# Reordering of the prologue steps on the tensor and scalar engines: turn, routing, first norm and graph head for the first groups

A Trainium2 kernel in raw Bass, reviewed for correctness before it was run.

## The reference

~~~python
import numpy as np
import jax
import jax.numpy as jnp
def _softmax(x, axis=-1):
    return jax.nn.softmax(x, axis=axis)
def _gelu(x):
    return jax.nn.gelu(x, approximate=True)
def _silu(x):
    return jax.nn.silu(x)
def _sigmoid(x):
    return jax.nn.sigmoid(x)
def _layernorm(x, axis=-1, eps=1e-05):
    m = jnp.mean(x, axis=axis, keepdims=True)
    v = jnp.var(x, axis=axis, keepdims=True)
    return (x - m) / jnp.sqrt(v + eps)
def _scatter_add(tgt, idx, src, axis=0):
    return tgt.at[idx].add(src)
def _segment_sum(src, seg, n):
    return jax.ops.segment_sum(src, seg, n)
kernel_name = 'mk_adj_ffn_d1_adj_r2_aa1d55'
def setup_inputs(seed: int=0):
    np.random.seed(seed)
    _w = jnp.asarray
    def _rec_inputs():
        import jax
        import jax.numpy as jnp
        _gk = jax.random.key(seed)
        x = -0.0002928 + 1 * jax.random.normal(jax.random.fold_in(_gk, 1), (64, 128, 128), jnp.float32)
        _a = jax.random.bernoulli(jax.random.fold_in(_gk, 2), 0.015625, (128, 128))
        _a = jnp.logical_or(_a, jnp.swapaxes(_a, -1, -2))
        _a = jnp.logical_or(_a, jnp.eye(128, dtype=bool))
        _af = _a.astype(jnp.float32)
        _af = _af * jax.random.uniform(jax.random.fold_in(_gk, 3), (128, 128), jnp.float32, 0.05, 1)
        adj = _af
        return (x, adj)
    x, adj = _rec_inputs()
    def _L0_gnn_setup():
        import jax, jax.numpy as jnp
        import numpy as np
        N = 2048
        NFEAT, NHID, NCLASS = (128, 256, 128)
        B = 4
        def _slconv(x, adj, S, W):
            support = jnp.einsum('bnf,fh->bnh', x, W)
            weighting = adj * S
            return jnp.einsum('nm,bmh->bnh', weighting, support)
        key = jax.random.key(seed)
        ks = jax.random.split(key, 6)
        x = jax.random.normal(ks[0], (B, N, NFEAT), dtype=jnp.float32)
        adj = jax.random.uniform(ks[1], (N, N), dtype=jnp.float32)
        S = jnp.ones((N, N), dtype=jnp.float32)
        W1 = jax.random.normal(ks[2], (NFEAT, NHID), dtype=jnp.float32) / np.sqrt(NFEAT)
        W2 = jax.random.normal(ks[3], (NHID, 2 * NHID), dtype=jnp.float32) / np.sqrt(NHID)
        W3 = jax.random.normal(ks[4], (2 * NHID, NCLASS), dtype=jnp.float32) / np.sqrt(2 * NHID)
        return {'x': x, 'adj': adj, 'S': S, 'W1': W1, 'W2': W2, 'W3': W3}
    _L0_gnn_all = _L0_gnn_setup()
    _L0_gnn_in = {k: v for k, v in _L0_gnn_all.items() if k in ('W1', 'W2', 'W3')}
    del _L0_gnn_all
    def _L0_ffn_setup():
        import jax, jax.numpy as jnp
        import numpy as np
        NUM_EXPERTS = 8
        TOP_K = 2
        B, S, D = (8, 4096, 128)
        def _moe(tokens, router_w, w1, b1, w2, b2):
            N = tokens.shape[0]
            E = router_w.shape[0]
            logits = tokens.astype(jnp.float32) @ router_w.astype(jnp.float32).T
            probs = jax.nn.softmax(logits, axis=-1)
            rw, re = jax.lax.top_k(probs, TOP_K)
            if TOP_K > 1:
                rw = rw / jnp.maximum(rw.sum(-1, keepdims=True), 1e-12)
            rw = rw.astype(tokens.dtype)
            combine = jnp.zeros((N, E), tokens.dtype).at[jnp.arange(N)[:, None], re].set(rw)
            out = tokens
            for e in range(E):
                h = jax.nn.gelu(tokens @ w1[e] + b1[e], approximate=False)
                y = h @ w2[e] + b2[e]
                out = out + combine[:, e:e + 1] * y
            return out
        key = jax.random.key(seed)
        ks = jax.random.split(key, 4)
        scale = 1.0 / np.sqrt(D).astype(np.float32)
        return {'input_embeddings': jax.random.normal(ks[0], (B, S, D), jnp.float32), 'router_w': jax.random.normal(ks[1], (NUM_EXPERTS, D), jnp.float32) * scale, 'w1': jax.random.normal(ks[2], (NUM_EXPERTS, D, D), jnp.float32) * scale, 'b1': jnp.zeros((NUM_EXPERTS, D), jnp.float32), 'w2': jax.random.normal(ks[3], (NUM_EXPERTS, D, D), jnp.float32) * scale, 'b2': jnp.zeros((NUM_EXPERTS, D), jnp.float32)}
    _L0_ffn_all = _L0_ffn_setup()
    _L0_ffn_in = {k: v for k, v in _L0_ffn_all.items() if k in ('router_w', 'w1', 'b1', 'w2', 'b2')}
    del _L0_ffn_all
    return {'x': x, 'adj': adj, 'L0_gnn_W1': _L0_gnn_in['W1'], 'L0_gnn_W2': _L0_gnn_in['W2'], 'L0_gnn_W3': _L0_gnn_in['W3'], 'L0_ffn_router_w': _L0_ffn_in['router_w'], 'L0_ffn_w1': _L0_ffn_in['w1'], 'L0_ffn_b1': _L0_ffn_in['b1'], 'L0_ffn_w2': _L0_ffn_in['w2'], 'L0_ffn_b2': _L0_ffn_in['b2']}
def reference(x, adj, L0_gnn_W1, L0_gnn_W2, L0_gnn_W3, L0_ffn_router_w, L0_ffn_w1, L0_ffn_b1, L0_ffn_w2, L0_ffn_b2):
    import jax
    import jax.numpy as jnp
    def _L0_gnn_ref(x, adj, S, W1, W2, W3):
        import jax, jax.numpy as jnp
        import numpy as np
        N = 2048
        NFEAT, NHID, NCLASS = (128, 256, 128)
        B = 4
        def _slconv(x, adj, S, W):
            support = jnp.einsum('bnf,fh->bnh', x, W)
            weighting = adj * S
            return jnp.einsum('nm,bmh->bnh', weighting, support)
        h = jax.nn.relu(_slconv(x, adj, S, W1))
        h = jax.nn.relu(_slconv(h, adj, S, W2))
        return _slconv(h, adj, S, W3)
    def _L0_ffn_ref(input_embeddings, router_w, w1, b1, w2, b2):
        import jax, jax.numpy as jnp
        import numpy as np
        NUM_EXPERTS = 8
        TOP_K = 2
        B, S, D = (8, 4096, 128)
        def _moe(tokens, router_w, w1, b1, w2, b2):
            N = tokens.shape[0]
            E = router_w.shape[0]
            logits = tokens.astype(jnp.float32) @ router_w.astype(jnp.float32).T
            probs = jax.nn.softmax(logits, axis=-1)
            rw, re = jax.lax.top_k(probs, TOP_K)
            if TOP_K > 1:
                rw = rw / jnp.maximum(rw.sum(-1, keepdims=True), 1e-12)
            rw = rw.astype(tokens.dtype)
            combine = jnp.zeros((N, E), tokens.dtype).at[jnp.arange(N)[:, None], re].set(rw)
            out = tokens
            for e in range(E):
                h = jax.nn.gelu(tokens @ w1[e] + b1[e], approximate=False)
                y = h @ w2[e] + b2[e]
                out = out + combine[:, e:e + 1] * y
            return out
        b, s, d = input_embeddings.shape
        tokens = input_embeddings.reshape(b * s, d)
        return _moe(tokens, router_w, w1, b1, w2, b2).reshape(b, s, d)
    x = x + _L0_gnn_ref(_layernorm(x, axis=-1), adj, adj, L0_gnn_W1, L0_gnn_W2, L0_gnn_W3)
    x = x + _L0_ffn_ref(_layernorm(x, axis=-1), L0_ffn_router_w, L0_ffn_w1, L0_ffn_b1, L0_ffn_w2, L0_ffn_b2)
    return x
_drawn_inputs = setup_inputs
def setup_inputs(seed=0):
    import zlib
    import numpy as np
    out = dict(_drawn_inputs(seed))
    spreads = {'L0_ffn_b1': (0.0, 0.464), 'L0_ffn_b2': (0.0, 0.333)}
    factors = {}
    for name, (base, spread) in spreads.items():
        noise = np.random.default_rng([zlib.crc32(name.encode()), seed]).standard_normal(out[name].shape)
        drawn = base * np.exp(spread * noise) if base else spread * noise
        out[name] = jnp.asarray(drawn.astype(out[name].dtype))
    for name, factor in factors.items():
        out[name] = (out[name] * factor).astype(out[name].dtype)
    return out
~~~

## The kernel before

This version passed the check below.

Parts that the change does not touch are left out, as marked.

~~~python
import concourse.bass as bass
from concourse import mybir
from concourse.alu_op_type import AluOpType as ALU
from contextlib import ExitStack
def gnn_moe_kernel(
    nc: bass.Bass,
    x: bass.AP,
    adj_t: bass.AP,
    gnn_w1: bass.AP,
    gnn_w2: bass.AP,
    gnn_w3: bass.AP,
    router_t: bass.AP,
    ffn_w1: bass.AP,
    ffn_b1_t: bass.AP,
    ffn_w2: bass.AP,
    ffn_b2: bass.AP,
    out: bass.AP,
):
    f32 = mybir.dt.float32
    f32r = mybir.dt.float32r
    u32 = mybir.dt.uint32
    ACT = mybir.ActivationFunctionType
    AX = mybir.AxisListType.X
    GROUPS, P, GF = x.shape
    F = gnn_w1.shape[0]
    B = GF // F
    T = B * P
# ... lines 28 to 31 left out
    E = ffn_w1.shape[1]
    TOP = 2
    BANK = 512
    BN = 6
    EPS = 1e-5
    GUARD = 1e-12
    DONE = 16
    GATED_BUFS = 4
    POOL_LOWS = (4, 5)
    PARTS = 4
    LOOP_FROM, LOOP_TO = 4, GROUPS - 2
    ctx = ExitStack()
    with ctx:
        def sb(name, shape, dt=f32):
            return ctx.enter_context(nc.sbuf_tensor(name, shape, dt))
        def pb(name):
            return ctx.enter_context(nc.psum_tensor(name, [P, BANK], f32))
        def sem(name):
            return ctx.enter_context(nc.semaphore(name))
# ... lines 51 to 125 left out
        ct_dram = nc.dram_tensor("ct_dram", [GROUPS, E, T], f32, kind="Internal").ap()
# ... lines 127 to 129 left out
        route_ps = pb("route_ps")
        hid_ps = [pb(f"hid_ps{i}") for i in range(2)]
        yt_ps = pb("yt_ps")
        early_ps = yt_ps
        graph_loaded = sem("graph_loaded")
        w1_loaded = sem("w1_loaded")
# ... lines 136 to 207 left out
        SOFTMAX_LINKS = 13
        def run_steps(eng, step):
            everything = dict(graph=True, next_group=True, load_ahead=True, select=True, experts=True)
            step(0, 0, **{**everything, "select": False, "experts": False})
            step(1, 1, **{**everything, "experts": False})
            step(2, 0, **everything)
# ... lines 214 to 218 left out
            step(LOOP_TO + 1, 1, **{**everything, "load_ahead": False, "next_group": False})
            step(GROUPS, 0, graph=False, next_group=False, load_ahead=False, select=True, experts=True)
            step(GROUPS + 1, 1, graph=False, next_group=False, load_ahead=False, select=False, experts=True)
        def lows_before(m, e):
            return m * (E - len(POOL_LOWS)) + sum(i not in POOL_LOWS for i in range(e + 1))
        def turns_late(s):
            return isinstance(s, int) and s < 3
        def ah_ahead(s):
            return isinstance(s, int) and 0 < s < 3
        def landed(group, parity, dmas=1):
            return (group - parity) * (DONE * dmas // 2) + DONE * dmas
        block = ctx.enter_context(nc.Block())
        @block.sync
        def _(sp):
# ... lines 233 to 247 left out
            sp.dma_start(b2_parts[last_rows, :].bitcast(f32), b2_lo[last_rows, :].bitcast(f32)).then_inc(b2_stacked, DONE)
            def step(s, parity, graph, next_group, load_ahead, select, experts):
                c, m = s - 1, s - 2
                if load_ahead:
                    x_from = x[bass.ds(s + 2, 1)].rearrange("o p (b f) -> (o p) b f", b=B)
                    sp.wait_ge(x1_done, s + 1)
                    sp.dma_start(x_sb[parity][:], x_from).then_inc(x_loaded[parity], DONE)
                if select:
                    ct_to = ct_dram[bass.ds(c, 1)].rearrange("o e t -> (o e) t")
                    gate_from = (ct_dram[bass.ds(c, 1)].rearrange("o e t -> o (e t)").partition_broadcast(P)
                                 .rearrange("p o (h e t) -> p (o h) e t", h=2, e=E // 2))
                    if not (isinstance(s, int) and s < 3):
                        sp.wait_ge(yt_ready, c - 1)
                    sp.wait_ge(ct_ready, c + 1)
# ... lines 262 to 274 left out
        def _(pool):
# ... lines 276 to 292 left out
            def first_scales(group):
# ... lines 294 to 297 left out
                nc.gpsimd.tensor_tensor(offset1[:], neg_mean[:], rstd1[:], ALU.mult).then_inc(offset1_done, 1)
            def step(s, parity, graph, next_group, load_ahead, select, experts):
                if select:
                    pool.wait_ge(shifted_done, s)
                    nc.gpsimd.tensor_tensor(exps[:].rearrange("p b e -> p (b e)"), euler[:],
                                            shifted[:].rearrange("p b e -> p (b e)"), ALU.pow).then_inc(exps_done, 1)
                if experts and (graph or select):
                    for e in POOL_LOWS:
                        pool.wait_ge(gated_hi_ready, (s - 2) * E + e + 1)
# ... lines 307 to 321 left out
        def _(dve):
# ... lines 323 to 341 left out
            def gate_expert(m, parity, e, final=False):
                dve.wait_ge(hid_ready, m * E + e + 1)
                if e % (E // 2) == 0:
                    dve.wait_ge(gate_loaded[parity][e // (E // 2)], landed(m, parity))
                if e >= GATED_BUFS and final:
                    dve.wait_ge(final_down, e - GATED_BUFS + 1)
                elif e >= GATED_BUFS:
# ... lines 349 to 361 left out
            def select_experts(c):
# ... lines 363 to 390 left out
                link(nc.vector.tensor_tensor(weighed[:], chosen[:], pair_w[:].unsqueeze(3).to_broadcast([P, B, TOP, E]),
                                             ALU.mult))
                if not (isinstance(c, int) and c == 0):
                    dve.wait_ge(ct_product, c)
                link(nc.vector.tensor_tensor(combine[:, :, 0, :], weighed[:, :, 0, :], weighed[:, :, 1, :], ALU.add))
# ... lines 396 to 407 left out
                round_off(xt_lo[parity][:], turn_ps[:], xt_hi[parity][:], xt_hi_ready, group + 1, xt_lo_ready)
            def second_norm(s):
                normalise(x1, moments2, rstd2, rstd2_done, xhat2, xhat2_done, s)
            def write_out(m, parity):
                dve.wait_ge(y_product, m + 1)
                dve.wait_ge(base_done, m + 1)
                if not (isinstance(m, int) and m < 2):
                    dve.wait_ge(out_stored[parity], (m - parity) * (DONE // 2))
                nc.vector.tensor_tensor(out_sb[parity][:].rearrange("p b f -> p (b f)"), turn_ps[:],
                                        base[parity][:].rearrange("p b f -> p (b f)"), ALU.add).then_inc(out_ready, 1)
            def step(s, parity, graph, next_group, load_ahead, select, experts):
                c, m = s - 1, s - 2
                if graph:
                    if not ah_ahead(s):
                        ah_low(s)
                    if turns_late(s):
                        if select:
                            second_norm(c)
                            first_moments(s + 1, 1 - parity)
                            turned_low(c, 1 - parity)
                            shift_logits(c)
                        if s == 1:
                            head_low(2, early_ps)
                        if experts:
                            gate_expert(m, parity, 0)
                            gate_expert(m, parity, 1)
                            gate_low(m, 0)
                    else:
                        gate_expert(m, parity, 0)
                        gate_expert(m, parity, 1)
                        turned_low(c, 1 - parity)
                        gate_low(m, 0)
                        shift_logits(c)
                    if experts:
                        gate_expert(m, parity, 2)
                        gate_low(m, 1)
                    if experts:
                        for e in (3, 4):
                            gate_expert(m, parity, e)
                            gate_low(m, e - 1)
                        gate_expert(m, parity, 5)
                    if select:
                        select_experts(c)
                    if experts:
                        gate_expert(m, parity, 6)
                    if not experts:
                        ah_low(s + 1)
                    dve.wait_ge(as3_product, s + 1)
                    if not (isinstance(s, int) and s == 0):
                        dve.wait_ge(base_done, s)
                    nc.vector.tensor_tensor(x1[:].rearrange("p b f -> p (b f)"), chain_ps[:],
                                            x_sb[parity][:].rearrange("p b f -> p (b f)"), ALU.add).then_inc(x1_done, 1)
                    dve.wait_ge(x1_done, s + 1)
                    norm_moments(x1, stats2, moments2, moments2_done)
                    if experts:
                        gate_expert(m, parity, 7)
                    if next_group and experts:
                        head_low(s + 1, chain_ps)
                    if not next_group:
                        second_norm(s)
                    if experts:
                        gate_low(m, 6)
                        gate_low(m, 7)
                    if next_group and experts:
                        second_norm(s)
                        if load_ahead:
                            first_moments(s + 2, parity)
                    elif not next_group:
                        turned_low(s, parity)
                elif select:
                    shift_logits(c)
                    gate_expert(m, parity, 0)
                    for e in range(1, 4):
                        gate_expert(m, parity, e)
                        gate_low(m, e - 1)
                    select_experts(c)
                    gate_low(m, 3)
                    for e in range(4, E):
                        gate_expert(m, parity, e)
                    gate_low(m, 6)
                    gate_low(m, 7)
                else:
                    for e in range(E):
                        gate_expert(m, parity, e, final=True)
                if experts:
                    write_out(m, parity)
            def split(raw, hi, lo, hi_done, lo_done):
                nc.vector.tensor_copy(hi[:], raw[:]).then_inc(hi_done, 1)
                round_off(lo[:], raw[:], hi[:], hi_done, 1, lo_done)
            dve.wait_ge(graph_loaded, DONE)
            nc.vector.tensor_tensor(a_t[:], adj_sb[:], adj_sb[:], ALU.mult).then_inc(a_ready, 1)
            first_moments(0, 0)
            dve.wait_ge(w1_loaded, DONE)
            split(w1_raw, w1_hi, w1_lo, w1_split_hi, w1_split)
            normalise(x_sb[0], moments1, rstd1, rstd1_done, xhat1, xhat1_done, 0)
            first_moments(1, 1)
            dve.wait_ge(w2_loaded, DONE)
            split(w2_raw, w2_hi, w2_lo, w2_split_hi, w2_split)
            dve.wait_ge(b2_loaded, (PARTS - 1) * DONE)
            split(b2_raw, b2_parts, b2_lo, b2_split_hi, b2_split)
            head_low(0, chain_ps)
            dve.wait_ge(up_loaded, DONE)
            nc.vector.tensor_copy(up_hi[:], up_raw[:])
            dve.wait_ge(down_loaded, DONE)
            nc.vector.tensor_copy(down_hi[:], down_raw[:]).then_inc(ffn_split_hi, 1)
            dve.wait_ge(ffn_split_hi, 1)
            nc.vector.tensor_tensor(up_lo[:], up_raw[:], up_hi[:].bitcast(f32), ALU.subtract)
            nc.vector.tensor_tensor(down_lo[:], down_raw[:], down_hi[:].bitcast(f32), ALU.subtract).then_inc(ffn_split, 1)
            head_low(1, early_ps)
            dve.wait_ge(consts_ready, 1)
            run_steps(dve, step)
        @block.scalar
        def _(act):
            def expert_hidden(m, e):
                act.wait_ge(hid_product, m * E + e + 1)
                nc.scalar.activation(hid[e][:], hid_ps[e % 2][:], ACT.Gelu,
                                     bias=b1_sb[:, e:e + 1]).then_inc(hid_ready, 1)
            def expert_high(m, e):
                act.wait_ge(gated_ready, m * E + e + 1)
                nc.scalar.activation(gated_hi[e][:], gated[e % GATED_BUFS][:], ACT.Copy).then_inc(gated_hi_ready, 1)
            def graph_head(group, bank):
                act.wait_ge(ax_product, group + 1)
                nc.scalar.activation(ax_hi[:], bank[:], ACT.Copy).then_inc(ax_hi_ready, 1)
            def graph_hidden1(group, k, banks):
                act.wait_ge(h1_product, group * 2 + k + 1)
                nc.scalar.activation(h1[:, 2 * k:2 * k + 2, :].rearrange("p b h -> p (b h)"), banks[k][:],
                                     ACT.Relu).then_inc(h1_ready, 1)
            def ah_high(group):
                for k in range(C1):
                    act.wait_ge(ah_product, group * C1 + k + 1)
                    nc.scalar.activation(ah_hi[:, k, :], pair_ps[k][:], ACT.Copy).then_inc(ah_hi_ready, 1)
            def turned_high(group, parity):
                act.wait_ge(xt_product, group + 1)
                nc.scalar.activation(xt[:], turn_ps[:], ACT.Copy).then_inc(xt_ready, 1)
                nc.scalar.activation(xt_hi[parity][:], turn_ps[:], ACT.Copy).then_inc(xt_hi_ready, 1)
            def first_norm(group, parity, half):
                act.wait_ge(offset1_done, group)
                for b in (2 * half, 2 * half + 1):
                    last = nc.scalar.activation(xhat1[:, b, :], x_sb[parity][:, b, :], ACT.Identity,
                                                bias=offset1[:, b:b + 1], scale=rstd1[:, b:b + 1])
                if half == 1:
                    last.then_inc(xhat1_done, 1)
            def combine_out(c):
                act.wait_ge(ct_product, c + 1)
                if not (isinstance(c, int) and c == 0):
                    act.wait_ge(ct_stored, c * DONE)
                nc.scalar.activation(ct_sb[:], route_ps[0:E, :], ACT.Copy)
                nc.scalar.activation(ct_parts[:], route_ps[0:PARTS * E, :], ACT.Copy).then_inc(ct_ready, 1)
            def step(s, parity, graph, next_group, load_ahead, select, experts):
                c, m = s - 1, s - 2
                if graph:
                    if not ah_ahead(s):
                        ah_high(s)
                    if isinstance(s, int) and s == 0:
                        graph_hidden1(1, 0, hid_ps)
                        graph_hidden1(1, 1, hid_ps)
                    if experts:
                        expert_hidden(m, 0)
                        expert_hidden(m, 1)
                    if not turns_late(s):
                        turned_high(c, 1 - parity)
                        expert_high(m, 0)
                    for j in range(C2):
                        act.wait_ge(h2_product, s * C2 + j + 1)
                        nc.scalar.activation(h2_t[:, j, :], pair_ps[j % 2][:], ACT.Relu).then_inc(h2_ready, 1)
                        if j == 0 and select and turns_late(s):
                            turned_high(c, 1 - parity)
                        if select and not experts:
                            if j == 1:
                                first_norm(2, 0, 0)
                                first_norm(2, 0, 1)
                            if j == 2:
                                graph_head(2, early_ps)
                        if experts:
                            if j == 0:
                                expert_hidden(m, 2)
                            expert_hidden(m, j + 3)
                            if j == 1 and turns_late(s):
                                expert_high(m, 0)
                                expert_high(m, 1)
                            if j > 0 or not turns_late(s):
                                expert_high(m, j + 1)
                            if next_group and j in (1, 2):
                                first_norm(s + 1, 1 - parity, j - 1)
                    if select and not experts:
                        graph_hidden1(2, 0, hid_ps)
                        graph_hidden1(2, 1, hid_ps)
                    act.wait_ge(s3_product, s + 1)
                    nc.scalar.activation(s3[:].rearrange("p b f -> p (b f)"), chain_ps[:], ACT.Copy).then_inc(s3_ready, 1)
                    if not experts:
                        ah_high(s + 1)
                    if experts:
                        expert_hidden(m, 7)
                        expert_high(m, 5)
                    if select:
                        combine_out(c)
                    if next_group and experts:
                        graph_head(s + 1, chain_ps)
                    if experts:
                        expert_high(m, 6)
                    if experts:
                        expert_high(m, 7)
                    if not next_group:
                        turned_high(s, parity)
                elif select:
                    for e in range(5):
                        expert_hidden(m, e)
                    expert_high(m, 0)
                    expert_hidden(m, 5)
                    expert_high(m, 1)
                    expert_hidden(m, 6)
                    expert_high(m, 2)
                    expert_hidden(m, 7)
                    expert_high(m, 3)
                    expert_hidden(m + 1, 0)
                    expert_hidden(m + 1, 1)
                    combine_out(c)
                    for e in range(4, E):
                        expert_high(m, e)
                    for e in range(2, 6):
                        expert_hidden(m + 1, e)
                else:
                    for e in range(6, E):
                        expert_hidden(m, e)
                if experts and (graph or select):
                    act.wait_ge(down_done, m + 1)
                    nc.scalar.activation(yt_sb[:], yt_ps[:], ACT.Copy).then_inc(yt_ready, 1)
                if next_group and experts:
                    graph_hidden1(s + 1, 0, pair_ps)
                    graph_hidden1(s + 1, 1, pair_ps)
            graph_head(0, chain_ps)
            first_norm(1, 1, 0)
            first_norm(1, 1, 1)
            graph_hidden1(0, 0, pair_ps)
            graph_hidden1(0, 1, pair_ps)
            graph_head(1, early_ps)
            act.wait_ge(b1_loaded, DONE)
            run_steps(act, step)
        @block.tensor
        def _(pe):
            def three_passes(dst, w_hi, w_lo, v_hi, v_lo, start, stop):
                nc.tensor.matmul(dst, w_hi, v_hi, start=start, stop=False)
                nc.tensor.matmul(dst, w_hi, v_lo, start=False, stop=False)
                return nc.tensor.matmul(dst, w_lo, v_hi, start=False, stop=stop)
            def expert_up(m, parity, e, first_waits=False):
                if e == 0:
                    pe.wait_ge(xt_lo_ready, m + 1)
                if e >= 2 or first_waits:
                    pe.wait_ge(hid_ready, m * E + e - 1)
                three_passes(hid_ps[e % 2][:], up_hi[:, e, :], up_lo[:, e, :], xt_hi[parity][:], xt_lo[parity][:],
                             True, True).then_inc(hid_product, 1)
            def expert_down(m, e):
                if e in POOL_LOWS:
                    pe.wait_ge(gated_lo_pool_ready, m * len(POOL_LOWS) + POOL_LOWS.index(e) + 1)
                else:
                    pe.wait_ge(gated_lo_ready, lows_before(m, e))
                last = three_passes(yt_ps[:], down_hi[:, e, :], down_lo[:, e, :], gated_hi[e][:], gated_lo[e][:],
                                    False, e == E - 1)
                if e == E - 1:
                    last.then_inc(down_done, 1)
            def graph_ax(group, bank):
                pe.wait_ge(xhat1_done, group + 1)
                if not (isinstance(group, int) and group < 3):
                    pe.wait_ge(x1_done, group)
                for b in range(B):
                    last = nc.tensor.matmul(bank[:, b * P:(b + 1) * P], xhat1[:, b, :], a_t[:], start=True, stop=True)
                last.then_inc(ax_product, 1)
            def graph_hidden1(group, k, banks):
                if k == 0:
                    pe.wait_ge(ax_lo_ready, group + 1)
                for b in (2 * k, 2 * k + 1):
                    dst = banks[k][:, (b % 2) * H1:(b % 2 + 1) * H1]
                    hi, lo = ax_hi[:, b * P:(b + 1) * P], ax_lo[:, b * P:(b + 1) * P]
                    nc.tensor.matmul(dst, hi, w1_hi[:], start=True, stop=False)
                    nc.tensor.matmul(dst, hi, w1_lo[:], start=False, stop=False)
                    last = nc.tensor.matmul(dst, lo, w1_hi[:], start=False, stop=True)
                last.then_inc(h1_product, 1)
            def graph_ah(group):
                pe.wait_ge(h1_ready, group * 2 + 1)
                for k in range(C1):
                    for b in range(B):
                        if k == 0 and b == 2:
                            pe.wait_ge(h1_ready, group * 2 + 2)
                        last = nc.tensor.matmul(pair_ps[k][:, b * P:(b + 1) * P], h1[:, b, k * P:(k + 1) * P], a_t[:],
                                                start=True, stop=True)
                    last.then_inc(ah_product, 1)
            def graph_hidden2(s, j):
                if j == 0:
                    pe.wait_ge(ah_lo_ready, (s + 1) * C1)
                if j >= 2:
                    pe.wait_ge(h2_ready, s * C2 + j - 1)
                for k in range(C1):
                    last = three_passes(pair_ps[j % 2][:], w2_hi[:, k, j * P:(j + 1) * P], w2_lo[:, k, j * P:(j + 1) * P],
                                        ah_hi[:, k, :], ah_lo[:, k, :], k == 0, k == C1 - 1)
                last.then_inc(h2_product, 1)
            def graph_out(s, j):
                pe.wait_ge(h2_ready, s * C2 + j + 1)
                for b in range(B):
                    last = nc.tensor.matmul(chain_ps[:, b * F:(b + 1) * F], h2_t[:, j, b * P:(b + 1) * P], w3g[:, j, :],
                                            start=(j == 0 and b == 0), stop=(j == C2 - 1), skip_group_check=True)
                return last
            def combine_across(c):
                pe.wait_ge(combine_done, c + 1)
                for b in range(B):
                    last = nc.tensor.transpose(route_ps[0:PARTS * E, b * P:(b + 1) * P],
                                               combine[:, b, :, :].rearrange("p k e -> p (k e)"), ident[:])
                last.then_inc(ct_product, 1)
            def turn(group):
                pe.wait_ge(xhat2_done, group + 1)
                for b in range(B):
                    last = nc.tensor.transpose(turn_ps[:, b * P:(b + 1) * P], xhat2[:, b, :], ident[:])
                last.then_inc(xt_product, 1)
            def route(group):
                pe.wait_ge(xt_ready, group + 1)
                if not (isinstance(group, int) and group == 0):
                    pe.wait_ge(ct_ready, group)
                for b in range(B):
                    last = nc.tensor.matmul(route_ps[:, b * E:(b + 1) * E], xt[:, b * P:(b + 1) * P], router[:],
                                            start=True, stop=True)
                last.then_inc(logits_product, 1)
            def expert_biases(m):
                pe.wait_ge(ct_ready, m + 1)
                nc.tensor.matmul(yt_ps[:], b2_parts[:], ct_parts[:], start=True, stop=False)
            def expert_sum(m, turned):
                pe.wait_ge(xt_lo_ready, turned)
                pe.wait_ge(yt_ready, m + 1)
                for b in range(B):
                    last = nc.tensor.transpose(turn_ps[:, b * F:(b + 1) * F], yt_sb[:, b * P:(b + 1) * P], ident[:])
                last.then_inc(y_product, 1)
            def step(s, parity, graph, next_group, load_ahead, select, experts):
                c, m = s - 1, s - 2
                if graph:
                    if not ah_ahead(s):
                        graph_ah(s)
                    if isinstance(s, int) and s == 0:
                        graph_hidden1(1, 0, hid_ps)
                        graph_hidden1(1, 1, hid_ps)
                    if experts:
                        expert_up(m, parity, 0)
                        expert_up(m, parity, 1)
                        expert_biases(m)
                    if not turns_late(s):
                        pe.wait_ge(out_ready, s - 2)
                        turn(c)
                    graph_hidden2(s, 0)
                    if select and turns_late(s):
                        turn(c)
                    if experts:
                        expert_up(m, parity, 2)
                        if turns_late(s):
                            expert_up(m, parity, 3)
                            route(c)
                        else:
                            route(c)
                            expert_up(m, parity, 3)
                    for j in range(1, C2):
                        graph_hidden2(s, j)
                        if experts:
                            expert_up(m, parity, j + 3)
                        if j == 1 and select and not experts:
                            route(c)
                        graph_out(s, j - 1)
                        if select and not experts:
                            if j == 2:
                                graph_ax(2, early_ps)
                            if j == 3:
                                graph_hidden1(2, 0, hid_ps)
                                graph_hidden1(2, 1, hid_ps)
                    graph_out(s, C2 - 1).then_inc(s3_product, 1)
                    if experts:
                        expert_up(m, parity, 7)
                        expert_down(m, 0)
                    else:
                        graph_ah(s + 1)
                    pe.wait_ge(s3_ready, s + 1)
                    nc.tensor.matmul(chain_ps[:], a_t[:], s3[:].rearrange("p b f -> p (b f)"), start=True,
                                     stop=True).then_inc(as3_product, 1)
                    if select:
                        combine_across(c)
                    if experts:
                        expert_down(m, 1)
                    if next_group and experts:
                        graph_ax(s + 1, chain_ps)
                    if experts:
                        expert_down(m, 2)
                        expert_down(m, 3)
                    if experts:
                        expert_down(m, 4)
                        expert_down(m, 5)
                    if not next_group:
                        turn(s)
                    if experts:
                        expert_down(m, 6)
                        expert_down(m, 7)
                    if next_group and experts:
                        graph_hidden1(s + 1, 0, pair_ps)
                        graph_hidden1(s + 1, 1, pair_ps)
                    elif not next_group:
                        route(s)
                    if experts:
                        expert_sum(m, s if next_group else s + 1)
                elif select:
                    expert_up(m, parity, 0)
                    expert_biases(m)
                    for e in range(1, E):
                        expert_up(m, parity, e)
                    for e in range(3):
                        expert_down(m, e)
                    for e in range(2):
                        expert_up(m + 1, 1 - parity, e, first_waits=True)
                    combine_across(c)
                    expert_down(m, 3)
                    for e in range(2, 4):
                        expert_up(m + 1, 1 - parity, e)
                    for e in range(4, E):
                        expert_down(m, e)
                    for e in range(4, 6):
                        expert_up(m + 1, 1 - parity, e)
                    expert_sum(m, s)
                else:
                    for e in range(6, E):
                        expert_up(m, parity, e)
                    pe.wait_ge(ct_ready, m + 1)
                    pe.wait_ge(out_ready, m)
                    for b in range(B):
                        nc.tensor.matmul(turn_ps[:, b * F:(b + 1) * F], ct_parts[:, b * P:(b + 1) * P], b2_parts[:],
                                         start=b == 0, stop=False, skip_group_check=True)
                    for e in range(E):
                        pe.wait_ge(gated_ready, m * E + e + 1)
                        for b in range(B):
                            last = nc.tensor.matmul(turn_ps[:, b * F:(b + 1) * F], gated[e % GATED_BUFS][:, b * P:(b + 1) * P],
                                                    down_raw[:, e, :], start=False, stop=e == E - 1, skip_group_check=True)
                        last.then_inc(final_down if e < E - 1 else y_product, 1)
            pe.wait_ge(a_ready, 1)
            graph_ax(0, chain_ps)
            pe.wait_ge(w1_split, 1)
            graph_hidden1(0, 0, pair_ps)
            graph_hidden1(0, 1, pair_ps)
            graph_ax(1, early_ps)
            pe.wait_ge(w2_split, 1)
            pe.wait_ge(w3_loaded, DONE)
            pe.wait_ge(consts_ready, 1)
            pe.wait_ge(router_loaded, DONE)
            pe.wait_ge(b2_stacked, DONE)
            pe.wait_ge(ffn_split, 1)
            run_steps(pe, step)
_OUT = "out_dram"
def kernel(x, adj, L0_gnn_W1, L0_gnn_W2, L0_gnn_W3, L0_ffn_router_w, L0_ffn_w1, L0_ffn_b1, L0_ffn_w2, L0_ffn_b2):
    import numpy as np
    import concourse.bacc as bacc
    from concourse import mybir as mb
    from concourse.bass_utils import run_bass_kernel_spmd
    batches, nodes, features = x.shape
    per_group = 4
    groups = batches // per_group
    def grouped(a):
        return a.reshape(groups, per_group, nodes, features).transpose(0, 2, 1, 3).reshape(groups, nodes, -1)
    laid_out = {
        "x": grouped(np.asarray(x)),
        "adj_t": np.asarray(adj).T,
        "gnn_w1": np.asarray(L0_gnn_W1),
        "gnn_w2": np.asarray(L0_gnn_W2),
        "gnn_w3": np.asarray(L0_gnn_W3),
        "router_t": np.asarray(L0_ffn_router_w).T,
        "ffn_w1": np.asarray(L0_ffn_w1).transpose(1, 0, 2),
        "ffn_b1_t": np.asarray(L0_ffn_b1).T,
        "ffn_w2": np.asarray(L0_ffn_w2).transpose(1, 0, 2),
        "ffn_b2": np.asarray(L0_ffn_b2),
    }
    nc = bacc.Bacc("TRN2", target_bir_lowering=False, num_devices=1)
    arrays, args = {}, []
    for name, a in laid_out.items():
        a = np.ascontiguousarray(a)
        arrays[f"in_{name}"] = a
        args.append(nc.dram_tensor(f"in_{name}", a.shape, mb.dt.from_np(a.dtype), kind="ExternalInput").ap())
    out = nc.dram_tensor(_OUT, (groups, nodes, per_group * features), mb.dt.float32, kind="ExternalOutput").ap()
    gnn_moe_kernel(nc, *args, out)
    result = run_bass_kernel_spmd(nc, [arrays], core_ids=[0]).results[0][_OUT]
    return (result.reshape(groups, nodes, per_group, features).transpose(0, 2, 1, 3)
            .reshape(batches, nodes, features))
~~~

## The change

The change rearranges the two pipeline-filling steps (s = 1 and s = 2) so that neither PE nor ACT stalls on the layer-norm and transpose chain of the previous group. In step 1 the turn moves behind the first output product, routing goes one round later, and the first hidden layer of group 2 moves behind `s3`. In step 2 the turn follows expert-up 3, and routing follows expert-up 4. The arithmetic and the steady-state loop stay as they are.

~~~diff
--- before.py
+++ after.py
@@ -569,33 +569,34 @@
                         expert_high(m, 0)
                     for j in range(C2):
                         act.wait_ge(h2_product, s * C2 + j + 1)
                         nc.scalar.activation(h2_t[:, j, :], pair_ps[j % 2][:], ACT.Relu).then_inc(h2_ready, 1)
-                        if j == 0 and select and turns_late(s):
+                        if j == 1 and select and not experts:
                             turned_high(c, 1 - parity)
-                        if select and not experts:
-                            if j == 1:
-                                first_norm(2, 0, 0)
-                                first_norm(2, 0, 1)
-                            if j == 2:
-                                graph_head(2, early_ps)
+                        if j == 2 and select and not experts:
+                            first_norm(2, 0, 0)
+                            first_norm(2, 0, 1)
+                        if j == 3 and select and not experts:
+                            graph_head(2, early_ps)
                         if experts:
                             if j == 0:
                                 expert_hidden(m, 2)
                             expert_hidden(m, j + 3)
+                            if j == 0 and turns_late(s):
+                                turned_high(c, 1 - parity)
                             if j == 1 and turns_late(s):
                                 expert_high(m, 0)
                                 expert_high(m, 1)
                             if j > 0 or not turns_late(s):
                                 expert_high(m, j + 1)
                             if next_group and j in (1, 2):
                                 first_norm(s + 1, 1 - parity, j - 1)
-                    if select and not experts:
-                        graph_hidden1(2, 0, hid_ps)
-                        graph_hidden1(2, 1, hid_ps)
                     act.wait_ge(s3_product, s + 1)
                     nc.scalar.activation(s3[:].rearrange("p b f -> p (b f)"), chain_ps[:], ACT.Copy).then_inc(s3_ready, 1)
                     if not experts:
+                        if select:
+                            graph_hidden1(2, 0, hid_ps)
+                            graph_hidden1(2, 1, hid_ps)
                         ah_high(s + 1)
                     if experts:
                         expert_hidden(m, 7)
                         expert_high(m, 5)
@@ -749,36 +750,37 @@
                     if not turns_late(s):
                         pe.wait_ge(out_ready, s - 2)
                         turn(c)
                     graph_hidden2(s, 0)
-                    if select and turns_late(s):
-                        turn(c)
                     if experts:
                         expert_up(m, parity, 2)
                         if turns_late(s):
                             expert_up(m, parity, 3)
-                            route(c)
+                            turn(c)
                         else:
                             route(c)
                             expert_up(m, parity, 3)
                     for j in range(1, C2):
                         graph_hidden2(s, j)
                         if experts:
                             expert_up(m, parity, j + 3)
-                        if j == 1 and select and not experts:
-                            route(c)
+                        if select and turns_late(s):
+                            if j == 1 and experts or j == 2 and not experts:
+                                route(c)
                         graph_out(s, j - 1)
                         if select and not experts:
-                            if j == 2:
+                            if j == 1:
+                                turn(c)
+                            if j == 3:
                                 graph_ax(2, early_ps)
-                            if j == 3:
-                                graph_hidden1(2, 0, hid_ps)
-                                graph_hidden1(2, 1, hid_ps)
                     graph_out(s, C2 - 1).then_inc(s3_product, 1)
                     if experts:
                         expert_up(m, parity, 7)
                         expert_down(m, 0)
                     else:
+                        if select:
+                            graph_hidden1(2, 0, hid_ps)
+                            graph_hidden1(2, 1, hid_ps)
                         graph_ah(s + 1)
                     pe.wait_ge(s3_ready, s + 1)
                     nc.tensor.matmul(chain_ps[:], a_t[:], s3[:].rearrange("p b f -> p (b f)"), start=True,
                                      stop=True).then_inc(as3_product, 1)
~~~

## The check

The check is the build for the chip, then a run in the instruction-level simulator with its race detector on. The run must end, and the outputs must be finite and agree with the reference within bounds. The ways it can end:

A. it passes
B. a data race: two accesses to the same memory (SBUF, PSUM or DRAM) that nothing orders, a PSUM bank conflict among them
C. a semaphore race: a wait that different increments can meet, or an increment or clear that is not ordered with a wait and can change what the wait sees
D. deadlock or hang: instructions wait on each other for ever, whether the build finds the cycle, the simulator stops, or the run times out
E. NaN or inf turns up in an output or on the way
F. wrong values: finite, but they differ from the reference by more than the check allows
G. a read of memory that was never written or still holds another tile's data, or an access out of bounds
H. the build refuses the kernel: no space, an operand or instruction that the hardware rules do not allow, or a check of the builder such as low-precision accumulation
I. the chip stops the program with an error

## The review, before the run

Only s = 1 (`select`, no experts) and s = 2 change. `turns_late` is false from s = 3, and no other step has `select and not experts`.

**New PE order, step 1.** hidden2(1,0), hidden2(1,1), out(1,0), turn(0), hidden2(1,2), route(0), out(1,1), hidden2(1,3), out(1,2), ax(2), out(1,3), hidden1(2,0), hidden1(2,1), ah(2).

**Deadlock, step 1.**
- ACT does relu 0, relu 1, `turned_high(0)`, relu 2, `first_norm(2)`, relu 3, `graph_head(2)`, `s3`, h1, ah. Each wait is met by an earlier PE instruction, except that of `first_norm(2)`, which is for Pool's `offset1_done` 2.
- route(0) needs `xt_ready` 1, which needs turn(0) and `h2_product` 6; both are issued before it.
- hidden1(2,0) needs `ax_lo_ready` 3, from DVE `head_low(2)` behind `shift_logits(0)`. route(0) is already past.

**Deadlock, step 2.** `expert_up(0,4)` needs `hid_ready` 3, which ACT gives at j = 0. route(1) needs `turned_high(1)`, also at j = 0. `expert_high(0,0)` needs DVE past `shift_logits(1)`, which route(1) releases. No cycle.

**hid_ps, pair_ps.** hidden1(2) reuses `hid_ps` after group 1's reads, covered by `h1_ready` 4. ah(2) overwrites `pair_ps` after out(1,3) waited `h2_ready` 8. Safe.

**early_ps (= yt_ps).** ax(2) follows PE's wait on `ax_lo_ready` 2. `expert_biases(0)` waits `ct_ready` 1, behind `head_low(2)` on DVE. Safe.

**turn_ps, xt, xhat1.** turn(1) stays behind `expert_up(0,0)`, which waits `xt_lo_ready` 1. `turned_high(1)` follows route(0) through `s3_product` 2. `first_norm(2)` follows `ax_product` 2. Safe.

**route_ps.** route(1) waits `ct_ready` 1. Safe.

**chain_ps, the least trusted place.** In step 0 PE writes the final graph product there (`as3_product`), and DVE reads it in `nc.vector.tensor_tensor(x1[:]..., chain_ps[:], ...)`, which increments `x1_done` to 1. The next PE write is `graph_out(1, 0)`, with `start=True` at j = 0, b = 0. Its only wait is `pe.wait_ge(h2_ready, s * C2 + j + 1)`, that is, 5.

No wait on that path implies that the DVE read has finished:
- hidden2(1,0) waits `ah_lo_ready` 4. DVE gives it from `ah_low(s + 1)` in step 0, which stands before `dve.wait_ge(as3_product, s + 1)` and the x1 add.
- hidden2(1,1) has no wait, because both its conditions need j == 0 or j >= 2.
- `h2_ready` 5 is ACT's relu after `h2_product` 5. At the end of step 0 ACT does `s3` and `ah_high(1)`, and waits on nothing DVE does after x1.
- PE waits on `x1_done` only in `graph_ax`, and there only for group 3 and later.

Before the change, `turn(c)` stood right behind hidden2(1,0). Its `pe.wait_ge(xhat2_done, group + 1)` is met by `second_norm(0)`, which DVE runs after x1. That wait guarded the bank incidentally. Now turn(0) is issued after `graph_out(s, j - 1)` at j == 1, so the guard comes one product too late.

In step 2, turn(1) still precedes out(2,0), so that step stays ordered.

In time the gap is wide. Twelve 512-column matmuls and a relu lie between the as3 product and out(1,0), while DVE reads 512 columns. The simulated values would therefore probably be right. A happens-before race detector still sees a DVE read and a PE write of one PSUM bank with no semaphore path. The Trainium skill's PSUM page says the hardware does not arbitrate such accesses and that they must be guarded by semaphore per bank.

**Semaphore counts, shapes, numerics.** Each moved call still runs once per group with the same values; `h1_ready` reaches 6 and `ax_product` 3. No operand, dtype or flag changes. The moved transposes and products use other banks than the open accumulation in `chain_ps`.

Chances: A 7%, B 86%, C 1%, D 2%, E 0.5%, F 1.5%, G 1%, H 0.5%, I 0.5%.

Forecast: B

## The result

The version failed with a data race.

~~~text
PsumBankConflict: PSUM bank conflict (core 0): PE WRITE(chain_ps) and the earlier DVE READ(chain_ps) both use PSUM bank 0, partitions 0-31, and nothing orders them: the earlier instruction is DVE instruction #38 and engine PE is only synchronized with DVE instructions through #37. Two engines may not access one 2048-byte PSUM bank within the same 32-partition quadrant at the same time, reads included and whether or not their bytes overlap (here partitions 0-127 on DVE and 0-127 on PE): the bank is one single-ported RAM per partition and the hardware does not arbitrate. On trn2 the NEFF runs to completion and NRT reports TRAINIUM_NC_ERROR_TYPE_PSUM_COLLISION (NRT_EXEC_COMPLETED_WITH_ERR, code 1004), a colliding read can return corrupted data and a colliding Activation or DVE write is mostly dropped; measured for every pairing of a PE write, an Activation read or write and a DVE read or write in one block, clean across quadrants and across banks. Order the two with a semaphore wait, or put them on different banks. (neuron-cc's scheduler fences such pairs, in a pass concourse does not run; Tile serializes the accesses to each PSUM bank.)
Prior Instruction I-468 : DVE TensorTensor wait:S[as3_product]>=1 out=[dt.float32@x1_set:[[512, 128], [1, 512]]] in=[dt.float32@chain_ps_set:[[512, 128], [1, 512]], dt.float32@x_sb0_set:[[512, 128], [1, 512]]] op=AluOpType.add  update:S[x1_done]++1
Current Instruction I-2212 :  PE Matmult wait:S[h2_ready]>=5 out=[dt.float32@chain_ps_set:[[512, 128], [1, 128]]] in=[dt.float32@w3g_set:[[512, 128], [1, 128]], dt.float32@h2_t_set:[[2048, 128], [1, 128]]] start_tensor_calc=True stop_tensor_calc=False tile_size=(128, 128) tile_position=(0, 0) 
~~~

## The repair

A later version passed the same check. Against the failing version:

~~~diff
--- before.py
+++ after.py
@@ -697,18 +697,20 @@
                     pe.wait_ge(ah_lo_ready, (s + 1) * C1)
                 if j >= 2:
                     pe.wait_ge(h2_ready, s * C2 + j - 1)
                 for k in range(C1):
                     last = three_passes(pair_ps[j % 2][:], w2_hi[:, k, j * P:(j + 1) * P], w2_lo[:, k, j * P:(j + 1) * P],
                                         ah_hi[:, k, :], ah_lo[:, k, :], k == 0, k == C1 - 1)
                 last.then_inc(h2_product, 1)
             def graph_out(s, j):
                 pe.wait_ge(h2_ready, s * C2 + j + 1)
+                if j == 0 and ah_ahead(s):
+                    pe.wait_ge(x1_done, s)
                 for b in range(B):
                     last = nc.tensor.matmul(chain_ps[:, b * F:(b + 1) * F], h2_t[:, j, b * P:(b + 1) * P], w3g[:, j, :],
                                             start=(j == 0 and b == 0), stop=(j == C2 - 1), skip_group_check=True)
                 return last
             def combine_across(c):
                 pe.wait_ge(combine_done, c + 1)
                 for b in range(B):
                     last = nc.tensor.transpose(route_ps[0:PARTS * E, b * P:(b + 1) * P],
                                                combine[:, b, :, :].rearrange("p k e -> p (k e)"), ident[:])
~~~

## Why

**The fault.** `chain_ps` is written by PE at the end of step 0 (`as3_product`). DVE then reads it in the x1 add, `nc.vector.tensor_tensor(x1[:]..., chain_ps[:], ...)`, which increments `x1_done`. PE's next write to that bank is `graph_out(1, 0)`. After the change no semaphore path leads from that read to that write.

**Matching the message.** C2 is 4, because 512 hidden columns are split into blocks of 128. In `graph_out` the wait is `pe.wait_ge(h2_ready, s * C2 + j + 1)`. A wait for 5 therefore means s = 1, j = 0, and `start_tensor_calc=True` marks b = 0. On the DVE side `wait:S[as3_product]>=1` is the x1 add of step 0, where s + 1 = 1.

**What PE had waited for by then.**
- `graph_hidden2(1, 0)` waits `ah_lo_ready` for (1 + 1) * 2 = 4. DVE gives this in `ah_low(s + 1)` of step 0, which stands just before the x1 add.
- `graph_hidden2(1, 1)` waits for nothing, since its conditions are `j == 0` and `j >= 2`.
- `h2_ready` 5 comes from ACT's relu. ACT in turn has waited only for PE, for the load of b1, and for Pool's `offset1_done` of group 1, none of which lies behind the add.

This fits "only synchronized with DVE instructions through #37" while the add is #38. The body of `ah_low` is left out above, so taking #37 to be its last instruction is an inference.

**What the change removed.** Before it, `turn(c)` followed `graph_hidden2(1, 0)`. Its `pe.wait_ge(xhat2_done, group + 1)` is met by `second_norm(0)`, which DVE runs after the x1 add, so it ordered the bank as a side effect. The change puts `turn(0)` after `graph_out(s, j - 1)` at j == 1, so that order arrives one product too late.

**Why only step 1.** From group 3 on, `graph_ax` waits `x1_done` before it writes `chain_ps`. Groups 1 and 2 are excluded there by `group < 3`, and their `graph_ax` writes `early_ps`, so `graph_out` is the first writer of `chain_ps` in steps 1 and 2. In step 2, `turn(1)` still comes before `graph_out(2, 0)`, and its wait for `xhat2_done` 2 covers the add of step 1.

**The repair.** In `graph_out` it adds `if j == 0 and ah_ahead(s):` and `pe.wait_ge(x1_done, s)`. At s = 1 this waits for 1, the increment attached to the reading add itself. The write therefore cannot begin before the read completes, which is a cure and not a way to silence the check. It cannot deadlock, because the add needs `as3_product` 1, which PE issued in step 0.

At s = 2 the same lines wait for 2. By the order above, `turn(1)` already guarantees that, so there the wait looks redundant. A version with the wait at s = 1 alone was not run.

The repair undoes none of the reordering. Its two added lines are the whole difference from the failing version, and that version passed. The other moved calls therefore do not make this check fail once that wait is there. `route(0)` also stood before `graph_out(1, 0)`, but its wait for `xt_ready` depends on `turn(0)` and carried the same order.

**Not settled.** The runs do not show whether the two accesses would ever overlap in time. They also do not show whether the failing version's values were right.

## On a chip

By the Trainium skill's PSUM page, two engines on one bank and quadrant at the same moment are not arbitrated: the run ends with status 1004 and a colliding read can return wrong data, which here would go into x1. By the code, twelve 512-column matmuls stand between the as3 product and this write, so an overlap is unlikely in practice but nothing forbids it; no chip run is shown.

## The review in hindsight

The review named the right letter, bank, pair of instructions and step. The deciding step was to ask which wait on PE's path to `graph_out(1, 0)` implies that the x1 add has finished. It went through `ah_lo_ready` 4, the missing wait in `graph_hidden2(1, 1)` and `h2_ready` 5 one by one, and found that all of them reach back only to DVE work before the add.

It also saw that the old position of `turn(c)` had carried the order through `xhat2_done`, and that step 2 keeps it. The message and the repair agree with the missing order in step 1. The repair waits in step 2 as well, so no run tests that step in its new order without the wait. Its remark that the simulated values "would therefore probably be right" remains unconfirmed, since the check stopped at the bank conflict. No real flaw shows.

## What to carry to other kernels

When a call that contains a wait is moved later, list every buffer that the engine touches between the old place and the new one, and find for each a remaining wait that covers the last access by another engine. A wait on one value, here `xhat2_done`, can be the only thing that orders an unrelated PSUM bank. Check the prologue steps separately where the steady-state guard is switched off for small indices, as with `group < 3`. Give a bank that is written again its own wait, next to the write, on the semaphore of each reader, so that moving other calls does not remove it.
